# A change to a kernel

A Trainium2 kernel in raw Bass. Each change is traced through the code before it is run; then its result is given, and at the end why.

## The inputs

From the reference program:

~~~python
kernel_name = 'mk_recurrent_d2_jaxref_r8_56ee85'
~~~

The reference program's inputs, by name, type and shape:

~~~text
L0_attn_x: float32 [4, 1024, 128]
L0_attn_Wq: float32 [128, 128]
L0_attn_Wk: float32 [128, 128]
L0_attn_Wv: float32 [128, 128]
L0_attn_Wproj: float32 [128, 128]
L0_attn_lq1: float32 [8]
L0_attn_lk1: float32 [8]
L0_attn_lq2: float32 [8]
L0_attn_lk2: float32 [8]
L0_ffn_w_gate: float32 [352, 128]
L0_ffn_w_up: float32 [352, 128]
L0_ffn_w_down: float32 [128, 352]
L1_attn_Wq: float32 [128, 128]
L1_attn_Wk: float32 [128, 128]
L1_attn_Wv: float32 [128, 128]
L1_attn_Wo: float32 [128, 128]
L1_attn_norm_const: float32 [1, 16, 1, 1]
L1_ffn_wg: float32 [8, 128]
L1_ffn_w1: float32 [8, 256, 128]
L1_ffn_w3: float32 [8, 256, 128]
L1_ffn_w2: float32 [8, 128, 256]
~~~

## The kernel

This version passes the check below. Parts that the changes do not touch are left out, as marked.

~~~python
import math
from contextlib import ExitStack, contextmanager
import numpy as np
import concourse.bass as bass
from concourse import mybir
F32 = mybir.dt.float32
F16 = mybir.dt.float16
U32 = mybir.dt.uint32
ALU = mybir.AluOpType
ACT = mybir.ActivationFunctionType
AX = mybir.AxisListType
ds = bass.ds
P = 128
BATCH, T, C = 4, 1024, 128
TILES = BATCH * T // P
GT = 4
GROUPS = TILES // GT
GN = GT * P
HEADS0 = 8
SUB = 2 * HEADS0
HD = 8
QUADS = 4
PAIRS = QUADS // 2
RB = P // QUADS
KB = T // P
QC = 512
NQC = T // QC
INNER = 352
BLK = 16
ICH = [(0, 128), (128, 128), (256, 96)]
HEADS1 = 16
EXPERTS, EI = 8, 256
TB = T // P
FIRST, EARLIER = BATCH - 1, BATCH - 2
ROOM = BATCH * TB
PLACES = EXPERTS * (ROOM + 1)
SEEN = (FIRST * 2 * T + EXPERTS * (P - 1)) // P
ROW = C + 2
BODY = 6
TRIO = BODY // 2
BODIES = -(-((BATCH * 2 * T + EXPERTS * (P - 1)) // P) // BODY)
HELD = ((EARLIER * 2 * T - EXPERTS * (P - 1) + P - 1) // P) // BODY
WHOLE = ((FIRST * 2 * T - EXPERTS * (P - 1) + P - 1) // P) // TRIO
PARTS = 4
PARTS_OF = PARTS * EXPERTS
LISTS = (0, HELD * BODY, BODIES * BODY)
# ... lines 47 to 53 stand in the diff
LN_EPS = 1e-5
FP4_SLOPE = 2.0 ** 22 / 6.0
FP4_BASE = 2.0 ** 22 * 4.0 / 3.0
FP4_SHRINK = 1.0 - 2.0 ** -22
class Memory:
    pass
def bcast(ap, axis, n):
    wide = ap.unsqueeze(axis)
    shape = list(wide.shape)
    shape[axis] = n
    return wide.broadcast_to(shape)
def once(eng, sem, count):
    if not (isinstance(count, int) and count <= 0):
        eng.wait_ge(sem, count)
@contextmanager
def phase(nc, label, carried=()):
    sems = list(carried)
    with ExitStack() as ctx:
        def sb(name, cols, dt=F32):
            return ctx.enter_context(nc.sbuf_tensor(f"{label}_{name}", [P, cols], dt))[:, :]
        def bank(name, banks=1, dt=F32):
            return ctx.enter_context(nc.psum_tensor(f"{label}_{name}", [P, banks * (512 if dt == F32 else 1024)], dt))[:, :]
        def sem(name):
            sems.append(nc.alloc_semaphore(name=f"{label}_{name}"))
            return sems[-1]
        yield sb, bank, sem
        nc.clear_and_free_semaphores(sems)
        nc.all_engine_barrier()
def load_x(eng, io, m, b, start=0, end=KB):
    src = io["L0_attn_x"].rearrange("b (t p) c -> b p t c", p=P)[b]
    dst = m.x[:, b * T:(b + 1) * T].rearrange("p (t c) -> p t c", c=C)
    return eng.dma_start(dst[:, start:end], src[:, start:end])
def project_phase(nc, io, m):
    with phase(nc, "project") as (sb, bank, sem), ExitStack() as ctx:
        HQK = 2 * SUB
        stats, moments = sb("stats", GT * 6), sb("moments", GT * 2)
        sdev, rstd, pad = sb("sdev", GT), sb("rstd", GT), sb("pad", 1)
        xn = [sb(f"xn{i}", GN) for i in range(2)]
        xn_t = [sb(f"xn_t{i}", GN) for i in range(2)]
        sq = sb("qk_square", GT * HQK * HD)
        ssum, sroot, rrms = sb("qk_sum", GT * HQK), sb("qk_root", GT * HQK), sb("qk_rrms", GT * HQK)
# ... lines 95 to 134 left out
        part = [[x.rearrange("p (h s d) -> p h s d", s=4, d=HD) for x in pair] for pair in parts]
        rot_h = [x.rearrange("p (h d) -> p h d", d=HD) for x in rot]
        def rope(half, at):
            r = m.rope[:, half * GT * HD:(half + 1) * GT * HD].rearrange("p (t k) -> p t k", k=HD)
            return bcast(r[:, :, at:at + HD // 2], 2, 2 * HQK)
        def halves(x):
            return x.rearrange("p (t n d) -> p t n d", t=GT, d=HD // 2)
        def run(eng, body, after=lambda u: None):
            def turn(u, odd, inner=False):
                body(*[(u + d, (odd + d) % 2) if inner or 0 <= u + d < GROUPS else None for d in (2, 1, 0, -1)])
            for u in range(-2, 1):
                turn(u, u % 2)
                after(u)
            with eng.Fori(0, GROUPS // 2 - 2) as it:
                turn(2 * it + 1, 1, True)
                turn(2 * it + 2, 0, True)
            for u in range(GROUPS - 3, GROUPS + 1):
                turn(u, u % 2)
                after(u)
        def qk_home(group, q):
            g, odd = group
            dst = m.qk[:, ds((g - odd) * (QUADS * T) + q * 2 * T, 2 * T)].rearrange("p (w n) -> p w n", w=2)
# ... lines 157 to 160 left out
        def _(dve):
            def body(a, b, c, d):
# ... lines 163 to 169 left out
                if a:
                    g, odd = a
                    once(dve, normed, g)
# ... lines 173 to 177 left out
                    for j in range(GT):
                        ins = nc.vector.bn_stats(stats[:, 6 * j:6 * j + 6], m.x[:, ds(g * GN + j * P, P)])
# ... lines 180 to 185 left out
                if c:
                    g, odd = c
                    dve.wait_ge(turned, g + 1)
                    once(dve, k_low, g)
# ... lines 190 to 196 left out
                if a:
# ... lines 198 to 201 left out
                    once(dve, xn_saved[odd], (g - odd) * 8)
                    once(dve, x_turned, g - 1)
                    for j in range(GT):
                        ins = nc.vector.tensor_scalar(xn[odd][:, j * P:(j + 1) * P], m.x[:, ds(g * GN + j * P, P)],
# ... lines 206 to 229 left out
            def round_weights(start, end):
                for n in range(start, end):
# ... lines 232 to 273 left out
            run(dve, body, after)
        @block.sync
        def _(sp):
# ... lines 277 to 288 left out
            with sp.Fori(0, GROUPS // 2) as it:
                for half in range(2):
                    sp.wait_ge(normed, 2 * it + half + 1)
                    sp.dma_start(m.xn[:, ds((2 * it + half) * GN, GN)], xn[half]).then_inc(xn_saved[half], 16)
# ... lines 293 to 296 left out
        def _(pool):
# ... lines 298 to 309 left out
            nc.gpsimd.affine_select(out=m.ident, in_=m.ident, compare_op=ALU.not_equal, fill=1.0, base=0,
                                    pattern=[[-1, P]], channel_multiplier=1).then_inc(ident_made, 1)
            heads = m.block_mask.rearrange("p (h d) -> p h d", d=HD)
            nc.gpsimd.affine_select(out=heads, in_=heads, compare_op=ALU.is_ge, fill=0.0, base=0,
                                    pattern=[[-HD, HEADS1], [0, HD]], channel_multiplier=1).then_inc(const_made, 1)
            pool.wait_ge(const_made, 3)
            nc.gpsimd.affine_select(out=heads, in_=heads, compare_op=ALU.is_ge, fill=0.0, base=HD - 1,
                                    pattern=[[HD, HEADS1], [0, HD]], channel_multiplier=-1)
            run(pool, body)
        @block.scalar
        def _(act):
# ... lines 321 to 324 left out
            def body(a, b, c, d):
# ... lines 326 to 330 left out
                if b:
                    g, odd = b
                    for h in range(2):
# ... lines 334 to 337 left out
                        dst = m.v[:, ds((g - odd) * (T // 2), T)].rearrange("p (w t d) -> p t w d", w=PAIRS, d=C // PAIRS)
# ... lines 339 to 381 left out
            run(act, body, after)
        @block.tensor
        def _(pe):
# ... lines 385 to 387 left out
            def turn_quads(group, quads):
                g, odd = group
                for q in quads:
                    if q >= 2:
                        pe.wait_ge(qk_kept[q - 2], g + 1)
                    else:
                        once(pe, qk_kept[q + 2], g)
# ... lines 395 to 399 left out
            def body(a, b, c, d):
                if b:
# ... lines 402 to 405 left out
                    for h in range(2):
                        once(pe, half_normed[h], g)
                        once(pe, v_kept[h], g)
# ... lines 409 to 419 left out
                if a:
# ... lines 421 to 424 left out
                    once(pe, xt_kept, g)
# ... lines 426 to 443 left out
            def turn_weights(j):
                at = 0
                for src, rows, cols in jobs[j]:
                    ins = nc.tensor.transpose(ps_of[j][0:cols, at:at + rows], src, m.ident[0:rows, 0:rows])
                    at += rows
                ins.then_inc(w_turned, 1)
            pe.wait_ge(ident_made, 1)
            run(pe, body)
def chunk_units():
    units = []
    for qc in range(NQC):
        def seg(j, at=0):
            off = max(0, j * P - qc * QC)
            return j, off, at, QC - off
        first = qc * QC // P
        units += [(qc, [seg(j)]) for j in range(first + 1)]
        units += [(qc, [seg(first + 1), seg(first + 3, QC - P)]), (qc, [seg(first + 2)])]
# ... lines 461 to 490 left out
def normalise_heads(eng, m, u, rec, y):
    n = T // RB
    by_pair = y.rearrange("p (c w d) -> p c w d", w=PAIRS, d=2 * HD)
    for w in range(PAIRS):
        heads = m.ao[:, u * T + w * n * 2 * HD:u * T + (w + 1) * n * 2 * HD].rearrange("p (c d) -> p c d", d=2 * HD)
        ins = eng.tensor_tensor(by_pair[:, :, w], heads, bcast(rec[:, w * n:(w + 1) * n], 2, 2 * HD), ALU.mult)
    return ins
def attention_phase(nc, io, m):
    with phase(nc, "attend") as (sb, bank, sem), ExitStack() as ctx:
# ... lines 500 to 518 left out
        AO, NH = 2 * KB * RB, 2 * KB * RB // (2 * HD)
# ... lines 520 to 545 left out
        PERIOD = STEPS // GT
# ... lines 547 to 556 left out
        def at_tile(n, step, tick):
            i, rest = divmod(n - 4 * step - tick, 4 * PERIOD)
            return i if rest == 0 and 0 <= i < GT else None
        def run(eng, place):
            def body(it, first=False):
                for n in range(TICKS):
                    place(it, n)
                    if not first and n + TICKS <= LATE:
                        place(it - 1, n + TICKS)
            body(0, True)
            with eng.Fori(1, ITER - 1) as it:
                body(it)
            body(ITER - 1)
            for n in range(TICKS, LATE + 1):
                place(ITER - 1, n)
        block = ctx.enter_context(nc.Block())
        @block.sync
        def _(sp):
# ... lines 575 to 578 left out
            def clear(a):
                sp.dma_start(blank[ds(a, 1)].rearrange("a p r c -> (a p) r c"), bcast(zeros, 1, BLANK)).then_inc(slots_blank, 16)
            sp.wait_ge(zero_made, 1)
            with sp.Fori(1, ITER - 1) as it:
                for slot in range(2):
                    sp.wait_ge(s_made[NU - 1][1], 2 * it + slot + 1)
                    sp.dma_start(qk_slot[slot], m.qk[:, ds((2 * it + slot + 2) * 2 * T, 2 * T)]).then_inc(qk_staged[slot], 16)
# ... lines 586 to 591 left out
        def _(pool):
            def stage_v(it, slot):
                src = m.v[:, ds(it * AO, AO)].rearrange("p (j h d) -> p j h d", h=QUADS, d=2 * HD)
# ... lines 595 to 600 left out
            def mask(it, k):
                slot, u = divmod(k, NU)
                for pair in range(2):
                    pool.wait_ge(exp_made[u][pair], 2 * it + slot + 1)
                    pool.sem_inc(mask_go, 1)
                    for _, _, at, _ in UNITS[u][1]:
                        edge = probs(k, pair)[:, :, at:at + P]
                        ins = nc.gpsimd.affine_select(out=edge, in_=edge, compare_op=ALU.is_ge, fill=0.0, base=0,
                                                      pattern=[[0, 2], [1, P]], channel_multiplier=-1)
                    ins.then_inc(masked[u], 1)
            def square_heads(it):
                once(pool, head_var_made, it)
                pool.wait_ge(o_joined[NQC - 1], it + 1)
                ao = m.ao[:, ds(it * AO, AO)]
                nc.gpsimd.tensor_tensor(head_sq, ao, ao, ALU.mult).then_inc(head_squared, 1)
            def quad(it, slot, last=False, heads_of=None):
                for u, (qc, segs) in enumerate(UNITS):
                    k = slot * NU + u
                    if u == 3 and not last:
                        once(pool, pv_made[NU - 1], 2 * it + slot)
# ... lines 621 to 637 left out
            with pool.Fori(1, ITER - 1) as it:
# ... lines 639 to 647 left out
        def _(act):
            def exp(it, k, pair):
# ... lines 650 to 653 left out
                else:
                    once(act, pv_made[NU + u - PROBS // 2], 2 * it + slot)
# ... lines 656 to 659 left out
            def first_heads_dev(n):
                act.wait_ge(head_var_made, 2)
                once(act, first_rec_made, n)
# ... lines 663 to 676 left out
            run(act, place)
        @block.vector
        def _(dve):
            def divide_o(it, slot, qc):
# ... lines 681 to 686 left out
                if slot == 1:
                    dve.wait_ge(o_divided[qc], 2 * it + 2)
                    both = m.ao[:, ds(it * AO + qc * NOB * 2 * HD, NOB * 2 * HD)].rearrange("p (c d) -> p c d", d=2 * HD)
                    nc.vector.tensor_tensor(both, dst, o_scaled[qc].rearrange("p (c d) -> p c d", d=2 * HD),
                                            ALU.add).then_inc(o_joined[qc], 1)
            def round_x(it, part):
                ins = fp4_part(nc, dve, part, m.xn[:, ds(it * GN, GN)], x_buf, xq, 1e-12, xq_step, it + 1)
                if part == FP4_PARTS - 1:
                    ins.then_inc(xq_made, 1)
            def place(it, n):
# ... lines 697 to 702 left out
                if n == 1:
                    dve.wait_ge(x_turned, it + 1)
                    once(dve, up_made, 4 * it)
# ... lines 706 to 725 left out
                if (i := at_tile(n, DOWN + 1, 2)) is not None:
                    dve.wait_ge(ty_made, 4 * it + i + 1)
                    nc.vector.scalar_tensor_tensor(out=m.g0[:, ds(it * GN + i * P, P)], in0=ty, scalar=1.0, in1=ps_f[:, 0:P],
# ... lines 729 to 739 left out
                if n == LATE:
# ... lines 741 to 744 left out
                    nc.vector.tensor_reduce(m.head_var[:, ds(it * NH, NH)], head_sq.rearrange("p (n d) -> p n d", d=2 * HD),
# ... lines 746 to 751 left out
            run(dve, place)
        @block.tensor
        def _(pe):
            def wait_free(it, *use):
# ... lines 756 to 762 left out
                elif user[0] == "gate":
                    once(pe, h_made, 4 * it + user[1] + 1)
                else:
                    once(pe, exp_made[user[1] % NU][user[2]], 2 * it + user[1] // NU + 1)
# ... lines 767 to 776 left out
            def scores(it, k, pair):
                slot, u = divmod(k, NU)
                qc, segs = UNITS[u]
                first = isinstance(it, int) and it == 0
                qk = m.qk[:, slot * 2 * T:(slot + 1) * 2 * T] if first else qk_slot[slot]
                if u == 0:
                    once(pe, qk_staged[slot], 16 * it)
                wait_free(it, "scores", k, pair)
                dst = buffer("scores", k, pair)
                for j, off, at, cols in segs:
                    for s in range(2):
                        rows = slice(RB * (2 * pair + s), RB * (2 * pair + s + 1))
                        ins = nc.tensor.matmul(dst[:, s * QC + at:s * QC + at + cols], qk[rows, T + j * P:T + (j + 1) * P],
                                               qk[rows, qc * QC + off:(qc + 1) * QC], start=True, stop=True)
                ins.then_inc(s_made[u][pair], 1)
            def values(it, k):
# ... lines 793 to 796 left out
                if segs[0][0] == 0:
                    if qc >= 1:
                        pe.wait_ge(o_kept[qc - 1], 2 * it + slot + 1)
                    else:
                        once(pe, o_kept[NQC - 1], 2 * it + slot)
# ... lines 802 to 805 left out
                for j, off, at, cols in segs:
                    for s in range(QUADS):
                        ins = nc.tensor.matmul(ps_o[RB * s:RB * (s + 1), off:QC], v4[slot][:, j, s],
                                               probs(k, s // 2)[:, s % 2, at:at + cols],
                                               start=j == 0, stop=u in LAST and (j, off, at, cols) == segs[-1])
# ... lines 811 to 819 left out
            def turn_hidden(it, i):
                pe.wait_ge(hq_made, 4 * it + i + 1)
                once(pe, g_made, 4 * it + i)
# ... lines 823 to 831 left out
            def place(it, n):
                k, tick = divmod(n, 4)
                first = isinstance(it, int) and it == 0
                if k < STEPS:
                    alone = k % PERIOD == GATE
                    if n == 0 and not first:
                        turn_x(it)
                    if n == 4 * 2 + 2 and first:
# ... lines 840 to 853 left out
            run(pe, place)
# ... lines 855 to 862 left out
def load_tile(sp, m, s, t):
    return copy_tile(sp, m, s, sp.value_load(m.tile_place[0:1, ds(t, 1)], min_val=0, max_val=PLACES - 1))
def copy_tile(sp, m, s, place):
    src = m.slots.rearrange("(n p) c -> n p c", p=P)[ds(place, 1)].rearrange("a p c -> (a p) c")
    return sp.dma_start(m.x_pairs[s // TRIO][:, s % TRIO * ROW:(s % TRIO + 1) * ROW], src)
def scatter_rows(pool, m, rows, scattered):
    for t, c in rows:
        u, j = divmod(t, TB)
        pool.indirect_dma_start(m.slots, bass.IndirectOffsetOnAxis(m.slot_index[u][c][:, j:j + 1], 0),
                                m.rows[c][:, t * ROW:(t + 1) * ROW], None).then_inc(scattered, 16)
def linear_stage(nc, io, m, sb, bank, sem):
    HT = 2
    QKV = TB // HT
    NH = TB * HEADS0
# ... lines 877 to 888 left out
    LG = TB * EXPERTS
    order, logit, rest = (sb(n, LG) for n in ("expert_order", "logits", "logits_rest"))
# ... lines 891 to 893 left out
    before, earlier = sb("tokens_before", P), sb("parts_before", PARTS_OF * PARTS_OF)
    before16, ones16 = sb("tokens_before16", P, F16), sb("ones16", P, F16)
    tile_no, tile_nof = sb("tile_number_int", LIST, U32), sb("tile_number", LIST)
    own_no, own_nof = sb("own_number_int", 2, U32), sb("own_number", 2)
    tile_sel, tile_exp = sb("tile_select", 2 * PARTS_OF), sb("tile_expert", BODIES * BODY)
# ... lines 899 to 902 left out
    n_tiles, end, jump, step = (sb(n, PARTS_OF) for n in ("part_tiles", "part_end", "part_jump", "expert_step"))
    base = sb("part_base", PARTS_OF + 1)
    lead = [sb("lead", EXPERTS * EXPERTS), xt]
    tile_off = sb("tile_offset", LIST)
    digit, word, carry = sb("digit", BODIES * BODY), sb("body_word", BODIES), sb("carried_word", BODIES)
    after = sb("next_expert", BODIES, U32)
# ... lines 909 to 923 left out
    route, listed = sem("route"), sem("listed")
# ... lines 925 to 943 left out
    def run(eng, turn):
        for u in range(BATCH):
            turn(u, heads=u + 2 < BATCH, tokens=u + 1 < BATCH, result=u >= 1)
    def bank_pair(part):
        return c4[:, (part % 2) * HT:(part % 2 + 1) * HT]
    def sync(sp):
# ... lines 950 to 953 left out
        for u in range(BATCH):
            for h in range(2):
                sp.wait_ge(normed[h], u + 1)
            once(sp, end_normed, u)
            once(sp, row_copied, 16 * u)
            sp.dma_start(rows[1][:, u * TB:(u + 1) * TB, 0:C],
                         rows[0][:, u * TB:(u + 1) * TB, 0:C]).then_inc(row_copied, 16)
    def vector(dve):
        def head_rstd(u):
            dve.wait_ge(hdev_made, 1)
            at = slice(u * NH, (u + 1) * NH)
            nc.vector.reciprocal(hrstd[:, at], hdev[:, at]).then_inc(hrstd_made, 1)
        def turn_heads(u):
            dve.wait_ge(head_normed, u)
            once(dve, proj_made, u)
# ... lines 969 to 1003 left out
        def norm_terms(u):
            dve.wait_ge(sdev_made, u + 1)
            once(dve, normed[1], u)
# ... lines 1007 to 1027 left out
        def second_logits(u):
            then(nc.vector.scalar_tensor_tensor(out=rest, in0=hot1, scalar=-3.0e38, in1=logit, op0=ALU.mult, op1=ALU.add), u, 6)
            then(nc.vector.tensor_reduce(top2, grid(rest), AX.X, ALU.max), u, 7)
            for c, (a, b) in enumerate(((top1, top2), (top2, top1))):
                nc.vector.tensor_tensor(lead_of(c)[:, u * TB:(u + 1) * TB], a, b, ALU.subtract)
            then(nc.vector.tensor_tensor(grid(hot2), grid(rest), bcast(top2, 2, EXPERTS), ALU.is_equal), u, 8)
        def second_choice(u):
# ... lines 1035 to 1037 left out
            once(dve, rank_made, u)
# ... lines 1039 to 1042 left out
        def norm_qk(u, part):
# ... lines 1044 to 1046 left out
            if part == 0:
                once(dve, q_turned, u)
# ... lines 1049 to 1069 left out
        def next(ins, g, n):
            ins.then_inc(listed, 1)
            dve.wait_ge(listed, LIST_STEPS * g + n + 1)
# ... lines 1073 to 1086 left out
        def lead_parts(g):
# ... lines 1088 to 1090 left out
            next(nc.vector.tensor_tensor(base[:, 0:B].rearrange("p (s e) -> p s e", e=EXPERTS),
                                         until[:, 0:B].rearrange("p (s e) -> p s e", e=EXPERTS),
                                         bcast(first_base, 1, B // EXPERTS), ALU.add), g, 2)
            nc.vector.tensor_tensor(jump[:, 0:V], base[:, 1:V + 1], base[:, 0:V], ALU.subtract)
            before_of = earlier.rearrange("p (a b) -> p a b", b=PARTS_OF)[:, 0:V, 0:V]
            next(nc.vector.tensor_tensor(square(lead[g], V), before_of, bcast(n_tiles[:, 0:V], 1, V), ALU.mult), g, 3)
        def end_parts(g):
            V = PARTS_OF if g else EXPERTS
            nc.vector.tensor_tensor(jump[:, 0:V], jump[:, 0:V], n_tiles[:, 0:V], ALU.subtract)
            next(nc.vector.tensor_reduce(end[:, 0:V], square(lead[g], V), AX.X, ALU.add), g, 4)
        def code_tiles(g):
# ... lines 1102 to 1104 left out
            next(nc.vector.scalar_tensor_tensor(out=end[:, 0:V], in0=end[:, 0:V], scalar=-float(LISTS[g]),
                                                in1=n_tiles[:, 0:V], op0=ALU.add, op1=ALU.add), g, 5)
            sel, columns = tile_sel.rearrange("p (h v) -> p h v", h=2)[:, 0:g + 1, 0:V], code_in.rearrange("p (h c) -> p h c", h=2)
            for h in range(g + 1):
                ins = nc.vector.scalar_tensor_tensor(out=sel[:, h], in0=end[:, 0:V], scalar=own_nof[:, h:h + 1],
# ... lines 1110 to 1113 left out
        def place_tiles(g):
            at, width = slice(LISTS[g], LISTS[g + 1]), LISTS[g + 1] - LISTS[g]
# ... lines 1116 to 1121 left out
            nc.vector.scalar_tensor_tensor(out=tile_exp[:, at], in0=off, scalar=-16.0, in1=codes,
                                           op0=ALU.mult, op1=ALU.add)
            nc.vector.scalar_tensor_tensor(out=m.tile_place[:, at], in0=off, scalar=float(LISTS[g]),
                                           in1=tile_nof[:, 0:width], op0=ALU.add, op1=ALU.add).then_inc(lists_made, 1)
            dve.wait_ge(lists_made, g + 1)
        by_body = tile_exp.rearrange("p (b s) -> p b s", s=BODY)
# ... lines 1128 to 1130 left out
        def spell_words(g):
            lo, hi = LISTS[g] // BODY, LISTS[g + 1] // BODY
            at = slice(LISTS[g], LISTS[g + 1])
            word_step(nc.vector.scalar_tensor_tensor(out=tile_exp[:, at], in0=tile_exp[:, at], scalar=EXPERTS - 1.0, in1=digit[:, at],
                                                     op0=ALU.min, op1=ALU.mult), g, 1)
            nc.vector.tensor_reduce(word[:, lo:hi], by_body[:, lo:hi], AX.X, ALU.add)
            word_step(nc.vector.tensor_tensor(carry[:, lo:hi], by_body[:, lo:hi, BODY - 2], by_body[:, lo:hi, BODY - 1], ALU.add), g, 2)
            word_step(nc.vector.tensor_scalar(word[:, lo:hi], word[:, lo:hi], float(EXPERTS ** 2), None, ALU.mult), g, 3)
        def spell_bodies(g):
            lo, hi = LISTS[g] // BODY, LISTS[g + 1] // BODY
            one, last = max(lo, 1), max(lo - 1, 0)
            word_step(nc.vector.scalar_tensor_tensor(out=word[:, one:hi], in0=carry[:, one - 1:hi - 1],
                                                     scalar=float(EXPERTS) ** (2 - BODY), in1=word[:, one:hi],
# ... lines 1144 to 1146 left out
            word_step(nc.vector.tensor_scalar(after[:, last:hi - 1], after[:, last:hi - 1], 3 * (BODY + 2), None,
# ... lines 1148 to 1176 left out
        for i in range(BODY):
            nc.vector.memset(digit.rearrange("p (b s) -> p b s", s=BODY)[:, :, i], float(EXPERTS ** i))
# ... lines 1179 to 1183 left out
        nc.vector.memset(base[:, PARTS_OF:PARTS_OF + 1], float(EXPERTS * ROOM))
# ... lines 1185 to 1197 left out
        def turn(u, heads=True, tokens=True, result=True):
            first_choice(u)
            if result:
# ... lines 1201 to 1233 left out
        run(dve, turn)
# ... lines 1235 to 1237 left out
    def gpsimd(pool):
        def scatter(u, part):
# ... lines 1240 to 1246 left out
            pairs = [(u * TB + part, c) for c in range(2)]
            scatter_rows(pool, m, pairs, scattered[u])
        for c in range(2):
            nc.gpsimd.iota(m.rows[c].bitcast(U32).rearrange("p (t c) -> p t c", c=ROW)[:, :, C], pattern=[[2 * P, TILES]],
                           base=SPARE + c * P, channel_multiplier=1).then_inc(row_marked, 1)
        nc.gpsimd.memset(before, 1.0).then_inc(const_made, 1)
        nc.gpsimd.memset(earlier, 1.0).then_inc(const_made, 1)
        nc.gpsimd.iota(tile_no, pattern=[[1, LIST]], base=0, channel_multiplier=0)
        nc.gpsimd.iota(own_no, pattern=[[SQUARE, 2]], base=0, channel_multiplier=1).then_inc(numbers_made, 1)
        pool.wait_ge(const_made, 2)
        nc.gpsimd.affine_select(out=before, in_=before, compare_op=ALU.is_ge, fill=0.0, base=-1,
                                pattern=[[1, P]], channel_multiplier=-1).then_inc(const_made, 1)
        parts = earlier.rearrange("p (a b) -> p a b", b=PARTS_OF)
        nc.gpsimd.affine_select(out=parts, in_=parts, compare_op=ALU.is_ge, fill=0.0, base=-1,
                                pattern=[[1, PARTS_OF], [-1, PARTS_OF]], channel_multiplier=0).then_inc(const_made, 1)
# ... lines 1262 to 1264 left out
        def turn(u, heads=True, tokens=True, result=True):
# ... lines 1266 to 1271 left out
        run(pool, turn)
        pool.wait_ge(row_copied, 16 * BATCH)
        pool.wait_ge(index_made, BATCH)
    def scalar(act):
# ... lines 1276 to 1290 left out
        def square_qk(u, part):
# ... lines 1292 to 1294 left out
            else:
                once(act, nsum_made[QKV - 1], u)
# ... lines 1297 to 1315 left out
        def turn(u, heads=True, tokens=True, result=True):
            square_qk(u, 1)
            root_qk(u, 1)
            if result:
# ... lines 1320 to 1342 left out
        run(act, turn)
        nc.scalar.activation(warm, m.eps_ln, ACT.Tanh)
        return last
    def tensor(pe):
# ... lines 1347 to 1349 left out
        def project(u):
            once(pe, y_turned, u)
            once(pe, route, routed(u - 1, 0))
# ... lines 1353 to 1358 left out
        def turn_x(u):
            for h in range(2):
# ... lines 1361 to 1364 left out
                if h == 1:
                    once(pe, end_normed, u)
# ... lines 1367 to 1378 left out
        def project_qkv(u, part):
            if part >= 2:
                pe.wait_ge(qk_normed[part - 2], u + 1)
            else:
                once(pe, qk_normed[QKV + part - 2], u)
# ... lines 1384 to 1388 left out
        def count_ranks(u):
# ... lines 1390 to 1393 left out
            once(pe, s_kept, u)
# ... lines 1395 to 1400 left out
        def multiply_kv(u, part):
# ... lines 1402 to 1406 left out
            if part == 0:
                once(pe, s_kept, u)
# ... lines 1409 to 1432 left out
        def turn(u, heads=True, tokens=True, result=True):
            if tokens:
                project(u + 1)
            project_qkv(u, 1)
            if result:
                attend(u - 1)
            project_qkv(u, 2)
            count_ranks(u)
            project_qkv(u, 3)
            for part in range(QKV - 1):
                multiply_kv(u, part)
            if tokens:
                turn_x(u + 1)
                route_logits(u + 1)
            multiply_kv(u, QKV - 1)
            if tokens:
                project_qkv(u + 1, 0)
                stay_awake(2)
                multiply_kvo(u)
                stay_awake(3)
                turn_q(u)
        def last(what):
            if what == "multiplied":
                multiply_kvo(FIRST)
            if what == "turned":
                turn_q(FIRST)
            if what == "attended":
                attend(FIRST)
        run(pe, turn)
        return last
    stage = Memory()
    stage.sync, stage.vector, stage.gpsimd, stage.scalar, stage.tensor = sync, vector, gpsimd, scalar, tensor
    stage.lists_made, stage.words_made, stage.scattered, stage.w_loaded, stage.s_kept = (
        lists_made, words_made, scattered, w_loaded, s_kept)
    stage.wide = [*y, prod]
    stage.long = [qk, xt, v]
    stage.banks = [ps_c[:, i * 512:(i + 1) * 512] for i in range(4)] + [ps_f[:, 512:], ps_f[:, 0:512], ps_b[:, 0:512], ps_b[:, 512:]]
    return stage
def expert_stage(nc, io, out, m, L, sb, bank, sem):
    SB, APART = BODY, 2
    TT = 4
    HANDS, LINE = TILES // TT, 4
# ... lines 1475 to 1488 stand in the diff
    res = cut(m.g0, 0, (HANDS, TT * P))
    ps_h, ps_x = L.banks[0:3], L.banks[3:5]
    ps_y = L.banks[5:7]
    spare_made = sem("spare_made")
    share_made, weight_made = ([sem(f"{n}{i}") for i in range(2)] for n in ("share_made", "weight_made"))
    x_loaded = [sem(f"x_loaded{i}") for i in range(2)]
    x_turned = [sem(f"x_turned{i}") for i in range(SB)]
# ... lines 1496 to 1502 stand in the diff
            "y_loaded", "summed", "ty_made", "gated", "scaled", "stored"))
    send_go = sem("send_go")
    y_v = m.outputs[SPARE:SPARE + 2 * BATCH * T].rearrange("(n p) c -> p n c", p=P)
    out_v = out.rearrange("b (t p) c -> p (b t) c", p=P)
    by_tile = lambda x: x.rearrange("p (t c) -> p t c", c=C)
    x_tile = lambda s: x_in[s // TRIO][:, s % TRIO * ROW:s % TRIO * ROW + C]
    choice = lambda k, w: y_in[k % LINE].rearrange("p (t w c) -> p t w c", w=2, c=C)[:, :, w]
    tile = lambda x, k, j: x[k % LINE][:, j * P:(j + 1) * P]
    tokens = lambda x, k: x[:, k * TT * P:(k + 1) * TT * P]
    def nth(b, s):
        return SB * b + s + 1
    def experts(eng, b):
        word = eng.value_load(m.body_experts[0:1, ds(b, 1)], min_val=0, max_val=EXPERTS ** (SB + 3) - 1)
        known = {}
        def expert(i):
            if i not in known:
# ... lines 1519 to 1530 stand in the diff
            pairs(b)
        for n in range(AMID):
            b = BODIES - AMID + n
            pairs(b, end=b == BODIES - 1, part=n)
        rest(BODIES - 1)
    def hand_at(part, s, late):
        k, rest = divmod(BODY * part + s - late, 2) if part is not None else (-1, 0)
        return k if rest == 0 and 0 <= k < 2 * AMID else None
    ends = range(2 * AMID, HANDS)
    def sync(sp):
        def load_next(b, of=(0, 1)):
            for i in of:
                places = [sp.value_load(m.tile_place[0:1, ds(BODY * (b + 1) + s, 1)], min_val=0, max_val=PLACES - 1)
                          for s in range(TRIO * i, TRIO * i + TRIO)]
                sp.wait_ge(x_turned[TRIO * i + TRIO - 1], b + 1)
                sp.wait_ge(goal_kept[i], b + 1)
                sp.wait_ge(share_made[i], b + 1)
                for j in range(TRIO):
                    copy_tile(sp, m, TRIO * i + j, places[j]).then_inc(x_loaded[i], 16)
        def load_y(k):
            once(sp, summed[k % LINE], k // LINE)
            sp.dma_start(by_tile(y_in[k % LINE]), y_v[:, 2 * k * TT:2 * (k + 1) * TT]).then_inc(y_loaded[k % LINE], 16)
        def store(k):
            sp.wait_ge(res_made[k], 1)
            sp.dma_start(out_v[:, k * TT:(k + 1) * TT], by_tile(res[k])).then_inc(stored[k % LINE], 16)
        OLD = SEEN // BODY
        def rows_of(u):
            sp.wait_ge(L.scattered[u], 16 * 2 * TB)
        for u in range(EARLIER):
            rows_of(u)
        sp.wait_ge(L.lists_made, 1)
        for s in range(BODY):
            load_tile(sp, m, s, s).then_inc(x_loaded[s // TRIO], 16)
        load_next(0)
        with sp.Fori(1, HELD - 1) as b:
            load_next(b)
        sp.wait_ge(L.lists_made, 2)
        rows_of(EARLIER)
        with sp.Fori(HELD - 1, WHOLE // 2 - 1) as b:
            load_next(b)
        load_next(WHOLE // 2 - 1, of=(0,))
        rows_of(FIRST)
        load_next(WHOLE // 2 - 1, of=(1,))
# ... lines 1574 to 1588 stand in the diff
        for i in range(2):
            sp.wait_ge(x_loaded[i], 16 * TRIO * BODIES)
        for k in range(LINE):
# ... lines 1592 to 1606 stand in the diff
        scatter_rows(pool, m, [(FIRST * TB + j, c) for j in range(SOON) for c in range(2)], L.scattered[FIRST])
        later = [(t, c) for t in range(FIRST * TB + SOON, TILES) for c in range(2)]
        for b in range(EARLY):
            for i in range(2):
# ... lines 1611 to 1617 stand in the diff
        send(BODIES - 1, 0)
        add_x(1)
        send(BODIES - 1, 1)
        add_x(2)
    def vector(dve, list_rest):
        def activate(b, s):
            c = s % 3
            dve.wait_ge(th_made, nth(b, s))
            nc.vector.scalar_tensor_tensor(out=silu[c], in0=th[c], scalar=1.0, in1=ps_h[c][:, 0:EI], op0=ALU.add,
                                           op1=ALU.mult).then_inc(silu_made, 1)
# ... lines 1628 to 1637 stand in the diff
        def keep_y(b, s):
# ... lines 1639 to 1650 stand in the diff
            nc.vector.tensor_tensor(by_tile(y_sum[k % LINE]), choice(k, 0), choice(k, 1), ALU.add).then_inc(summed[k % LINE], 1)
        def finish(k):
            dve.wait_ge(ty_made[k % LINE], k // LINE + 1)
            nc.vector.scalar_tensor_tensor(out=y_sum[k % LINE], in0=ty[k % LINE], scalar=1.0, in1=y_sum[k % LINE], op0=ALU.add,
                                           op1=ALU.mult).then_inc(gated[k % LINE], 1)
            dve.wait_ge(gated[k % LINE], k // LINE + 1)
            nc.vector.scalar_tensor_tensor(out=res[k], in0=y_sum[k % LINE], scalar=0.125, in1=tokens(m.s1, k),
                                           op0=ALU.mult, op1=ALU.mult).then_inc(scaled[k % LINE], 1)
            if k >= ADDED:
                dve.wait_ge(scaled[k % LINE], k // LINE + 1)
                nc.vector.tensor_tensor(res[k], res[k], tokens(m.x, k), ALU.add).then_inc(res_made[k], 1)
        def pairs(b, first=False, end=False, part=None):
            for s in range(SB):
                if s % TRIO == 0:
                    keep_goal(b, s // TRIO)
                activate(b, s)
                if isinstance(b, int) and b < APART:
                    list_rest(b, s)
                if s % TRIO == 1:
                    weigh(b, s // TRIO)
                if s >= 2:
                    keep_y(b, s - 2)
                elif not first:
                    keep_y(b - 1, SB + s - 2)
                if (k := hand_at(part, s, 4)) is not None:
                    sum_choices(k)
                if (k := hand_at(part, s, 6)) is not None and k < 2 * AMID - 1:
                    finish(k)
        def rest(b):
            for s in (SB - 2, SB - 1):
                keep_y(b, s)
            finish(2 * AMID - 1)
            for k in ends[::2]:
# ... lines 1684 to 1690 stand in the diff
            nc.scalar.activation(x_t[s % 3], ps_x[s % 2][:, 0:P], ACT.Copy).then_inc(xt_kept, 1)
        def keep_w(b, s, expert):
            once(act, h_made, nth(b, s - 3))
            nc.scalar.activation(w_now[s % 3], m.w13[:, ds(expert * (2 * EI), 2 * EI)], ACT.Copy).then_inc(w_kept, 1)
        def share_out(b, i):
            act.wait_ge(x_loaded[i], 16 * TRIO * (b + 1))
            once(act, weight_made[i], b)
            nc.scalar.activation(share[i], x_in[i].rearrange("p (j c) -> p j c", c=ROW)[:, :, C + 1], ACT.Tanh,
                                 scale=0.5).then_inc(share_made[i], 1)
        def gate(k):
            act.wait_ge(summed[k % LINE], k // LINE + 1)
            nc.scalar.activation(ty[k % LINE], y_sum[k % LINE], ACT.Tanh, scale=0.125).then_inc(ty_made[k % LINE], 1)
        def pairs(b, first=False, end=False, part=None):
            expert = experts(act, b)
            for s in range(SB):
                if s % TRIO == 0:
                    share_out(b, s // TRIO)
                act.wait_ge(h_made, nth(b, s))
                nc.scalar.activation(th[s % 3], ps_h[s % 3][:, 0:EI], ACT.Tanh, scale=0.5).then_inc(th_made, 1)
                if s + 2 < SB:
                    keep_x(b, s + 2)
                elif not end:
                    keep_x(b + 1, s + 2 - SB)
                if s + 3 < SB:
                    keep_w(b, s + 3, expert(s + 5))
                elif not end:
                    if s + 3 == SB:
                        ahead = experts(act, b + 1)
                    keep_w(b + 1, s + 3 - SB, ahead(s + 5 - SB))
                if first and s == 0:
                    last("turned")
                if first and s == 1:
                    last("kept")
                if (k := hand_at(part, s, 5)) is not None:
                    gate(k)
        def rest(b):
            for k in ends[::2]:
                gate(k), gate(k + 1)
        for s in range(2):
            keep_x(0, s)
        act.wait_ge(L.w_loaded, 32)
        act.wait_ge(L.words_made, WORD_STEPS)
        first = experts(act, 0)
        keep_w(0, 0, first(2))
        last("multiplied")
        for s in range(1, 3):
            keep_w(0, s, first(s + 2))
        run(act, pairs, rest, listed=HELD - 2, known=lambda: act.wait_ge(L.words_made, 2 * WORD_STEPS))
    def tensor(pe, last):
        def turn_x(b, s):
            if s % TRIO == 0:
                pe.wait_ge(x_loaded[s // TRIO], 16 * TRIO * (b + 1))
            once(pe, xt_kept, nth(b, s - 2))
            nc.tensor.transpose(ps_x[s % 2][:, 0:P], x_tile(s), m.ident).then_inc(x_turned[s], 1)
        def up(b, s):
            pe.wait_ge(xt_kept, nth(b, s))
            pe.wait_ge(w_kept, nth(b, s))
            once(pe, a_made, nth(b, s - 3))
# ... lines 1749 to 1752 left out
        def down(b, s, expert):
            pe.wait_ge(a_made, nth(b, s))
            once(pe, y_kept, nth(b, s - 2))
            for c in range(2):
                ins = nc.tensor.matmul(ps_y[s % 2][:, 0:P], act_e[s % 3][:, c * P:(c + 1) * P],
                                       m.w2[:, ds(expert * EI + c * P, P)], start=c == 0, stop=c == 1)
            ins.then_inc(y_made, 1)
        def pairs(b, first=False, end=False, part=None):
            expert = experts(pe, b)
            for s in range(SB):
                if s >= 1:
                    up(b, s)
                if s + 2 < SB:
                    turn_x(b, s + 2)
                elif not end:
                    turn_x(b + 1, s + 2 - SB)
                if first and s == 0:
                    last("turned")
                if first and s == 1:
                    last("attended")
                if first and s == 3:
                    pe.wait_ge(L.s_kept, BATCH)
                if s >= 2:
                    down(b, s - 2, expert(s))
                elif not first:
                    down(b - 1, SB + s - 2, expert(s))
            if not end:
                up(b + 1, 0)
        def rest(b):
            expert = experts(pe, b)
            for s in (SB - 2, SB - 1):
                down(b, s, expert(s + 2))
# ... lines 1785 to 1790 left out
        run(pe, pairs, rest, known=lambda: pe.wait_ge(L.words_made, 2 * WORD_STEPS))
# ... lines 1792 to 1795 left out
def routed_phase(nc, io, out, m):
    with phase(nc, "routed") as (sb, bank, sem), ExitStack() as ctx:
        def named(make, stage):
            return lambda name, *rest: make(f"{stage}_{name}", *rest)
        L = linear_stage(nc, io, m, *(named(f, "linear") for f in (sb, bank, sem)))
# ... lines 1801 to 1823 left out
def build(nc, io, out):
    with ExitStack() as ctx:
        def sb(name, cols, dt=F32, ctx=ctx):
            return ctx.enter_context(nc.sbuf_tensor(name, [P, cols], dt))[:, :]
        m = Memory()
        m.slots = nc.dram_tensor("slots", (PLACES * P, ROW), F32, kind="Internal").ap()
        m.outputs = nc.dram_tensor("expert_outputs", (SPARE + 2 * BATCH * T, C), F32, kind="Internal").ap()
# ... lines 1831 to 1850 left out
        m.slot_index = [[sb(f"slot_index{u}_{c}", TB, U32) for c in range(2)] for u in range(BATCH)]
        m.tile_place = sb("tile_place", BODIES * BODY, U32)
        m.x_pairs = [sb(f"x_pairs{i}", TRIO * ROW) for i in range(2)]
        m.body_experts = sb("body_experts", BODIES, U32)
# ... lines 1855 to 1890 left out
~~~

## The check

Each version is built for the chip and then run in the instruction-level simulator with its race detector on. The run must end, and the outputs must be finite and agree with the reference within bounds. A version can fail by a data race, a semaphore race, a deadlock, NaN or inf, wrong values, a read of memory that it has not written, or a refusal by the build. The simulator fills memory that was never written with NaN and refuses most reads of bytes that still belong to an earlier tile. The race detector takes semaphore waits and drains, with what follows from them, as order. Queue order serves between TensorE's matmuls and transposes, except in the row-tile case below; on another engine it does not order a compute instruction's write after an earlier compute instruction's read, whatever the distance. It also counts as data races, when nothing orders them, two engines on one PSUM bank and 32-partition quadrant, reads included; two matmuls from different row tiles of one tiling mode into one bank and quadrant; and two Pool instructions in which different Q7 cores both read or both write the same 16 partitions, the cores being counted from each operand's start partition. A wait on an engine's compute instruction covers its earlier compute instructions. Most reads of SBUF or PSUM bytes last written under another tensor's name are refused, padding included.

## Change 1, to the kernel above

~~~diff
--- before.py
+++ after.py
@@ -47,7 +47,7 @@
 LIST = LISTS[2] - LISTS[1]
 SOON = 3
 BLANK = 11
-SPARE = BODY * P
+SPARE = 2 * BODY * P
 ROUND_MAGIC = 1.5 * 2.0 ** 23
 LAMBDA_INIT = 0.8 - 0.6 * math.exp(-0.3 * 4)
 RMS_EPS = float(np.finfo(np.float32).eps)
@@ -1475,14 +1475,15 @@
     AMID = 2
     EARLY = WHOLE * TRIO // BODY - 1
     ADDED = 3
+    PLACED = 4
     share, weight = ([sb(f"{n}{i}", TRIO) for i in range(2)] for n in ("share", "weight"))
     x_in = m.x_pairs
     cut = lambda x, at, n: [x[:, at + i * n[1]:at + (i + 1) * n[1]] for i in range(n[0])]
     th, silu, act_e, y_out = (cut(x, 0, (3, EI)) if n == 3 else cut(x, 0, (2, TRIO * P)) for x, n in zip(L.wide, (3, 3, 3, 2)))
+    y_out += cut(sb("y_out", 2 * TRIO * P), 0, (2, TRIO * P))
     w_now = cut(m.y_t, 0, (2, 2 * EI)) + cut(m.att_w, 0, (1, 2 * EI))
     x_t = cut(L.wide[2], 3 * EI, (2, P)) + cut(L.wide[3], 2 * TRIO * P, (1, P))
-    goal, spare = sb("goal", BODIES * BODY, U32), sb("spare_row", BODY, U32)
-    goal_now = [sb(f"goal_now{i}", TRIO, U32) for i in range(2)]
+    goal, spare = sb("goal", BODIES * BODY, U32), sb("spare_row", PLACED * TRIO, U32)
     y_in = cut(m.ao, 0, (LINE, 2 * TT * P))
     y_sum = cut(L.long[0], 0, (LINE, TT * P))
     ty = cut(L.long[1], 0, (LINE // 2, TT * P)) + cut(L.long[2], 0, (LINE // 2, TT * P))
@@ -1496,7 +1497,7 @@
     xt_kept, w_kept, h_made, th_made, silu_made, a_made, y_made, y_kept = (
         sem(n) for n in (
             "xt_kept", "w_kept", "h_made", "th_made", "silu_made", "a_made", "y_made", "y_kept"))
-    goal_kept, goal_set, y_sent = ([sem(f"{n}{i}") for i in range(2)] for n in ("goal_kept", "goal_set", "y_sent"))
+    goal_kept, y_sent = ([sem(f"{n}{i}") for i in range(k)] for n, k in (("goal_kept", 2), ("y_sent", PLACED)))
     res_made = [sem(f"res_made{k}") for k in range(HANDS)]
     y_loaded, summed, ty_made, gated, scaled, stored = (
         [sem(f"{n}{k}") for k in range(LINE)] for n in (
@@ -1519,12 +1520,10 @@
                 known[i] = (word >> (3 * i)) & (EXPERTS - 1)
             return known[i]
         return expert
-    def run(eng, pairs, rest, apart=1, listed=HELD - 1, known=lambda: None):
+    def run(eng, pairs, rest, listed=HELD - 1, known=lambda: None):
         pairs(0, first=True)
-        for b in range(1, apart):
-            pairs(b)
-        if apart < listed:
-            with eng.Fori(apart, listed) as b:
+        if listed > 1:
+            with eng.Fori(1, listed) as b:
                 pairs(b)
         known()
         with eng.Fori(listed, BODIES - AMID) as b:
@@ -1574,15 +1573,15 @@
         with sp.Fori(WHOLE // 2, OLD + 1) as b:
             load_next(b)
         load_next(OLD + 1, of=(0,))
-        for i in range(2):
-            sp.wait_ge(y_sent[i], 16 * TRIO * ((-(-SEEN // TRIO) + 1 - i) // 2))
+        for i in range(PLACED):
+            sp.wait_ge(y_sent[i], 16 * TRIO * ((-(-SEEN // TRIO) + PLACED - 1 - i) // PLACED))
         load_y(0), load_y(1)
         load_next(OLD + 1, of=(1,))
         load_y(2), load_y(3)
         load_y(4), load_y(5)
         store(0), store(1)
-        for i in range(2):
-            sp.wait_ge(y_sent[i], 16 * TRIO * BODIES)
+        for i in range(PLACED):
+            sp.wait_ge(y_sent[i], 16 * TRIO * 2 * BODIES // PLACED)
         load_y(6), load_y(7)
         for k in range(2, HANDS):
             store(k)
@@ -1592,15 +1591,17 @@
             sp.wait_ge(y_loaded[k], 16 * HANDS // LINE)
             sp.wait_ge(stored[k], 16 * HANDS // LINE)
     def prepare(pool):
-        nc.gpsimd.iota(spare, pattern=[[P, BODY]], base=0, channel_multiplier=1).then_inc(spare_made, 1)
+        nc.gpsimd.iota(spare, pattern=[[P, PLACED * TRIO]], base=0, channel_multiplier=1).then_inc(spare_made, 1)
     def gpsimd(pool):
         def send(b, i):
-            pool.wait_ge(goal_set[i], b + 1)
+            n = 2 * b + i
+            pool.wait_ge(goal_kept[i], b + 1)
             for j in range(TRIO):
+                at = BODY * b + TRIO * i + j
                 pool.wait_ge(y_kept, nth(b, TRIO * i + j))
                 pool.sem_inc(send_go, 1)
-                pool.indirect_dma_start(m.outputs, bass.IndirectOffsetOnAxis(goal_now[i][:, j:j + 1], 0),
-                                        y_out[i][:, j * P:(j + 1) * P], None).then_inc(y_sent[i], 16)
+                pool.indirect_dma_start(m.outputs, bass.IndirectOffsetOnAxis(goal[:, at:at + 1], 0),
+                                        y_out[n % PLACED][:, j * P:(j + 1) * P], None).then_inc(y_sent[n % PLACED], 16)
         def add_x(k):
             pool.wait_ge(scaled[k % LINE], k // LINE + 1)
             nc.gpsimd.tensor_tensor(res[k], res[k], tokens(m.x, k), ALU.add).then_inc(res_made[k], 1)
@@ -1611,7 +1612,7 @@
                 n = 2 * b + i
                 scatter_rows(pool, m, later[n * len(later) // (2 * EARLY):(n + 1) * len(later) // (2 * EARLY)], L.scattered[FIRST])
                 send(b, i)
-        with pool.Fori(EARLY, BODIES - 1) as b:
+        for b in range(EARLY, BODIES - 1):
             for i in range(2):
                 send(b, i)
         add_x(0)
@@ -1628,10 +1629,11 @@
             dve.wait_ge(silu_made, nth(b, s))
             nc.vector.tensor_tensor(act_e[c], silu[c], ps_h[c][:, EI:2 * EI], ALU.mult).then_inc(a_made, 1)
         def keep_goal(b, i):
+            n = (2 * b + i) % PLACED
             dve.wait_ge(x_loaded[i], 16 * TRIO * (b + 1))
             nc.vector.tensor_tensor(goal[:, ds(BODY * b + TRIO * i, TRIO)],
                                     x_in[i].bitcast(U32).rearrange("p (j c) -> p j c", c=ROW)[:, :, C],
-                                    spare[:, TRIO * i:TRIO * (i + 1)], ALU.max).then_inc(goal_kept[i], 1)
+                                    spare[:, TRIO * n:TRIO * (n + 1)], ALU.max).then_inc(goal_kept[i], 1)
         def weigh(b, i):
             dve.wait_ge(share_made[i], b + 1)
             nc.vector.tensor_scalar(weight[i], share[i], 1.0, None, ALU.add).then_inc(weight_made[i], 1)
@@ -1639,12 +1641,10 @@
             dve.wait_ge(y_made, nth(b, s))
             if s % TRIO == 0:
                 i = s // TRIO
-                once(dve, y_sent[i], 16 * TRIO * b)
-                dve.wait_ge(goal_kept[i], b + 1)
-                nc.vector.tensor_tensor(goal_now[i], goal[:, ds(BODY * b + TRIO * i, TRIO)], spare[:, TRIO * i:TRIO * (i + 1)],
-                                        ALU.max).then_inc(goal_set[i], 1)
+                n = 2 * b + i
+                once(dve, y_sent[n % PLACED], 16 * TRIO * (n // PLACED))
             dve.wait_ge(weight_made[s // TRIO], b + 1)
-            nc.vector.tensor_scalar(y_out[s // TRIO][:, s % TRIO * P:(s % TRIO + 1) * P], ps_y[s % 2][:, 0:P],
+            nc.vector.tensor_scalar(y_out[(2 * b + s // TRIO) % PLACED][:, s % TRIO * P:(s % TRIO + 1) * P], ps_y[s % 2][:, 0:P],
                                     weight[s // TRIO][:, s % TRIO:s % TRIO + 1], None, ALU.mult).then_inc(y_kept, 1)
         def sum_choices(k):
             dve.wait_ge(y_loaded[k % LINE], 16 * (k // LINE + 1))
@@ -1684,7 +1684,13 @@
                 sum_choices(k), sum_choices(k + 1)
                 finish(k), finish(k + 1)
         dve.wait_ge(spare_made, 1)
-        run(dve, pairs, rest, apart=APART)
+        pairs(0, first=True)
+        for b in range(1, BODIES - AMID):
+            pairs(b)
+        for n in range(AMID):
+            b = BODIES - AMID + n
+            pairs(b, end=b == BODIES - 1, part=n)
+        rest(BODIES - 1)
     def scalar(act, last):
         def keep_x(b, s):
             act.wait_ge(x_turned[s], b + 1)
~~~

### Trace

Step 1. The hunks in order.
- `SPARE` goes from 768 to 1536 rows: the front of `m.outputs`, the row marks and `y_v`.
- `PLACED = 4`. `y_out` gains two fresh SBUF slices, `spare` becomes 12 columns, and `goal_now` is dropped.
- `goal_set` is dropped and `y_sent` becomes four semaphores.
- `run` loses `apart`.
- The sync waits on `y_sent` get new counts, in two places.
- The `spare` iota has 12 columns.
- `send` waits on `goal_kept`, reads its offsets from `goal`, and uses slot `n % PLACED`.
- The later Pool loop becomes a Python loop.
- `keep_goal` picks its spare columns by `n`.
- `keep_y` loses the `goal_now` write and its `goal_kept` wait, and gets a new `y_sent` wait and slot.
- The Vector engine unrolls all bodies in Python.

Step 2. Constants. BODIES = ceil(71/6) = 12, since 9208 // 128 = 71. HELD = 25 // 6 = 4. WHOLE = 41 // 3 = 13. EARLY = 39 // 6 - 1 = 5. SEEN = 7160 // 128 = 55, and OLD = 9. Groups n = 2b + i run from 0 to 23.

Step 3. Do the spare rows still lie outside the real rows? The iota gives 128*col + p for col 0 to 11, so 0 to 1535. Marks start at `base=SPARE + c * P`, so 1536 upward, the last being 1536 + 31*256 + 128 + 127 = 9727. `m.outputs` has 1536 + 8192 = 9728 rows, and `y_v` starts at SPARE. The max against spare keeps real marks and replaces blank ones. The values are far below 2^24, so fp32 arithmetic is exact. All bounds hold.

Step 4. Buffers. `y_out` is a list from `cut`, so `+=` gives four entries, each 384 columns. Slots 0 and 1 are `L.wide[3]` columns 0 to 767, and `x_t`'s third slice starts at 768, so it is untouched. Slots 2 and 3 are a new tensor of 768 fp32 columns, 3072 bytes. `spare` adds 24 bytes and `goal_now` frees 24. The full SBUF total cannot be formed because many allocations are left out. The semaphore count is unchanged: `goal_set` had two, and `y_sent` gains two.

Step 5. Is the data of slot n % 4 overwritten while a DMA reads it? `keep_y` waits `y_sent[n % PLACED], 16 * TRIO * (n // PLACED)`. For n = 0 to 3 the count is 0, so `once` skips it. For n = 4 it is slot 0 at 48, met only by all three DMAs of n = 0. For n = 13 it is slot 1 at 144, after n = 1, 5 and 9. For n = 23 it is slot 3 at 240, after five groups. `send` increments the same index `n % PLACED`. The wait stands at s = 0 and s = 3, before the first write of the group, so the other two tiles follow it.

Step 6. Can increments of different groups mix on one semaphore? The Trainium skill's DMA page warns that two DMAs sharing a semaphore can fill each other's count. Here a group's three share it and every wait asks for the full 48. Group n + 4 is issued only after its `y_kept`, which follows the Vector wait for group n's completion. So no later group can stand in for an earlier one, for the sync waits either.

Step 7. Offsets. `send(b, i)` reads `goal[:, at:at + 1]` with at = 6b + 3i + j. The writer is `keep_goal(b, i)` on columns 6b + 3i to +2, incrementing `goal_kept[i]` once per body. The Pool wait is b + 1, so the column is written. Each column is written once, hence nothing overwrites it during a DMA. With b an int in both Pool loops, `at` is static. At n = 23 the last column is 71, and `goal` has 72.

Step 8. Are two scatters able to hit one spare row? Group n uses spare columns 3*(n % 4) to +2. `keep_goal` computes n as `(2 * b + i) % PLACED`, with b always an int on the Vector engine now, and `send` uses the same residue for its slot. Four outstanding groups have disjoint rows. Groups n and n + 4 share rows, and step 6 orders them. Real rows are marked uniquely. Had spare been kept at 6 columns, groups n and n + 2 would meet; they do not here.

Step 9. Sync counts. ceil(55/3) = 19 groups, n = 0 to 18. The expression (19 + 3 - i) // 4 gives 5, 5, 5, 4, and slots 0 to 3 hold 5, 5, 5, 4 of those groups. The final count is 48 * 24 // 4 = 288, six groups per slot. Both sets match, and every semaphore is waited to its end before the phase clears it.

Step 10. Deadlock around the end? `load_y(0)` needs groups up to 18, body 9's first half, kept in `pairs(9)`. The Pool reaches send 18 without `add_x`. `sum_choices(0)` is in `pairs(10)` at s = 4, after `keep_goal(10, 0)`, which `load_next(OLD + 1, of=(0,))` needs. `add_x(0)` waits on `finish(0)` in `pairs(11)` at s = 0. Only sends 22 and 23 come after it, and the Vector waits in `keep_y(11, ...)` need groups 18 and 19. No cycle forms; the Vector waits are looser than before.

Step 11. What else hung on the removed waits? The old `goal_kept` wait ordered the read of `goal` on the Vector engine, and that read is gone. `weight[i]` is rewritten by `weigh(b, i)` after reads in `keep_y`. `weigh(b, 0)` at s = 1 follows the `silu_made` wait of `activate(b, 1)`, an own-engine completion later than `keep_y(b - 1, 2)`. `weigh(b, 1)` at s = 4 likewise follows `keep_y(b - 1, 5)`, issued at s = 1. So that order never came from the removed lines. The PSUM reads in `keep_y` still wait `y_made`, and PE waits `y_kept`.

Step 12. Control flow. The Vector sequence is 0, then 1 to 9, then 10 and 11 with parts 0 and 1, then `rest(11)`. `list_rest` runs for b = 0 and 1 as before, because `b < APART` stops b = 2 onward. For ACT, listed = 2 gives Fori(1, 2) and Fori(2, 10); for PE listed = 3. Pool sends 0 to 4 in the early loop, 5 to 10 next, and 11 at the end. Each group is sent once.

Step 13. Operands. The iota, max and tensor_scalar keep their engines and memories; the weight pointer is SBUF fp32 and the input PSUM. `spare_made` is awaited before the first `keep_goal`. The new `y_out` bytes are written by `keep_y` before `send`, under `y_kept`.

Step 14. Weighing. No fault was found. The riskiest new access is the rewrite of a `y_out` slot and its spare rows with up to four groups in flight; `once(dve, y_sent[n % PLACED], 16 * TRIO * (n // PLACED))` closes it. The remaining doubt is 3 KiB of SBUF in an unseen total. The forecast is that it passes.

Verdict before the run: it passes the check (chance of passing: 86 in 100).

### Result

The version passed the check. It also gave the right result on a Trainium2 chip.

## Why change 1 passed

A near version failed with a semaphore race:

~~~text
SemaphoreRace: DVE (I-5135) waits for semaphore $204 routed_expert_y_sent0 >= 48, which can be met by Pool (I-5985) (incremented it to 16), Pool (I-5990) (incremented it to 32), Pool (I-5995) (incremented it to 48) and also by Pool (I-6023) (incremented it to 64), Pool (I-6028) (incremented it to 80), Pool (I-6033) (incremented it to 96): on hardware the wait may pass after either.
~~~

From that version to this one (the hunks that bear on the fault; one other is left out):

~~~diff
--- before.py
+++ after.py
@@ -48,5 +48,5 @@
 SOON = 3
 BLANK = 11
-SPARE = BODY * P
+SPARE = 2 * BODY * P
 ROUND_MAGIC = 1.5 * 2.0 ** 23
 LAMBDA_INIT = 0.8 - 0.6 * math.exp(-0.3 * 4)
@@ -1476,4 +1476,5 @@
     EARLY = WHOLE * TRIO // BODY - 1
     ADDED = 3
+    PLACED = 4
     share, weight = ([sb(f"{n}{i}", TRIO) for i in range(2)] for n in ("share", "weight"))
     x_in = m.x_pairs
@@ -1483,5 +1484,5 @@
     w_now = cut(m.y_t, 0, (2, 2 * EI)) + cut(m.att_w, 0, (1, 2 * EI))
     x_t = cut(L.wide[2], 3 * EI, (2, P)) + cut(L.wide[3], 2 * TRIO * P, (1, P))
-    goal, spare = sb("goal", BODIES * BODY, U32), sb("spare_row", BODY, U32)
+    goal, spare = sb("goal", BODIES * BODY, U32), sb("spare_row", PLACED * TRIO, U32)
     y_in = cut(m.ao, 0, (LINE, 2 * TT * P))
     y_sum = cut(L.long[0], 0, (LINE, TT * P))
@@ -1497,5 +1498,5 @@
         sem(n) for n in (
             "xt_kept", "w_kept", "h_made", "th_made", "silu_made", "a_made", "y_made", "y_kept"))
-    goal_kept, y_sent = ([sem(f"{n}{i}") for i in range(2)] for n in ("goal_kept", "y_sent"))
+    goal_kept, y_sent = ([sem(f"{n}{i}") for i in range(k)] for n, k in (("goal_kept", 2), ("y_sent", PLACED)))
     res_made = [sem(f"res_made{k}") for k in range(HANDS)]
     y_loaded, summed, ty_made, gated, scaled, stored = (
@@ -1575,6 +1574,6 @@
             load_next(b)
         load_next(OLD + 1, of=(0,))
-        for i in range(2):
-            sp.wait_ge(y_sent[i], 16 * TRIO * ((-(-SEEN // TRIO) + 1 - i) // 2))
+        for i in range(PLACED):
+            sp.wait_ge(y_sent[i], 16 * TRIO * ((-(-SEEN // TRIO) + PLACED - 1 - i) // PLACED))
         load_y(0), load_y(1)
         load_next(OLD + 1, of=(1,))
@@ -1582,6 +1581,6 @@
         load_y(4), load_y(5)
         store(0), store(1)
-        for i in range(2):
-            sp.wait_ge(y_sent[i], 16 * TRIO * BODIES)
+        for i in range(PLACED):
+            sp.wait_ge(y_sent[i], 16 * TRIO * 2 * BODIES // PLACED)
         load_y(6), load_y(7)
         for k in range(2, HANDS):
@@ -1593,7 +1592,8 @@
             sp.wait_ge(stored[k], 16 * HANDS // LINE)
     def prepare(pool):
-        nc.gpsimd.iota(spare, pattern=[[P, BODY]], base=0, channel_multiplier=1).then_inc(spare_made, 1)
+        nc.gpsimd.iota(spare, pattern=[[P, PLACED * TRIO]], base=0, channel_multiplier=1).then_inc(spare_made, 1)
     def gpsimd(pool):
         def send(b, i):
+            n = 2 * b + i
             pool.wait_ge(goal_kept[i], b + 1)
             for j in range(TRIO):
@@ -1602,5 +1602,5 @@
                 pool.sem_inc(send_go, 1)
                 pool.indirect_dma_start(m.outputs, bass.IndirectOffsetOnAxis(goal[:, at:at + 1], 0),
-                                        result(b, i)[:, j * P:(j + 1) * P], None).then_inc(y_sent[i], 16)
+                                        y_out[n % PLACED][:, j * P:(j + 1) * P], None).then_inc(y_sent[n % PLACED], 16)
         def add_x(k):
             pool.wait_ge(scaled[k % LINE], k // LINE + 1)
@@ -1630,8 +1630,9 @@
             nc.vector.tensor_tensor(act_e[c], silu[c], ps_h[c][:, EI:2 * EI], ALU.mult).then_inc(a_made, 1)
         def keep_goal(b, i):
+            n = (2 * b + i) % PLACED
             dve.wait_ge(x_loaded[i], 16 * TRIO * (b + 1))
             nc.vector.tensor_tensor(goal[:, ds(BODY * b + TRIO * i, TRIO)],
                                     x_in[i].bitcast(U32).rearrange("p (j c) -> p j c", c=ROW)[:, :, C],
-                                    spare[:, TRIO * i:TRIO * (i + 1)], ALU.max).then_inc(goal_kept[i], 1)
+                                    spare[:, TRIO * n:TRIO * (n + 1)], ALU.max).then_inc(goal_kept[i], 1)
         def weigh(b, i):
             dve.wait_ge(share_made[i], b + 1)
@@ -1641,7 +1642,8 @@
             if s % TRIO == 0:
                 i = s // TRIO
-                once(dve, y_sent[i], 16 * TRIO * (b - 1))
+                n = 2 * b + i
+                once(dve, y_sent[n % PLACED], 16 * TRIO * (n // PLACED))
             dve.wait_ge(weight_made[s // TRIO], b + 1)
-            nc.vector.tensor_scalar(result(b, s // TRIO)[:, s % TRIO * P:(s % TRIO + 1) * P], ps_y[s % 2][:, 0:P],
+            nc.vector.tensor_scalar(y_out[(2 * b + s // TRIO) % PLACED][:, s % TRIO * P:(s % TRIO + 1) * P], ps_y[s % 2][:, 0:P],
                                     weight[s // TRIO][:, s % TRIO:s % TRIO + 1], None, ALU.mult).then_inc(y_kept, 1)
         def sum_choices(k):
~~~

The rule: a wait must not be reachable by a different set of increments. The message applies it, and the Trainium skill's DMA page asks for one semaphore per in-flight slot, not one per stream.

The near version already had four `y_out` slots, but only two semaphores. Its wait `once(dve, y_sent[i], 16 * TRIO * (b - 1))` is skipped for bodies 0 and 1, so both bodies' sends for one half can be in flight on one semaphore. At body 2 the Vector engine waits for 48, meant for body 0's three scatters. Body 1's three also count there, and the message lists both triples (16 to 48, then 64 to 96). Since each scatter's increments arrive as engines finish, 48 does not show that body 0's slot is free.

Here `y_sent` has `PLACED` members. `send` increments `y_sent[n % PLACED]`, and `keep_y` waits for `16 * TRIO * (n // PLACED)` before any tile of group n is kept. Group n + 4 cannot be sent before group n is complete, so only group 0 can supply the 48 that group 4 awaits. The sync counts, 5, 5, 5, 4 groups and then six each, follow the same slots.

Twelve `spare` columns also separate the blank rows of four outstanding groups. The near version's six let groups n and n + 2 share rows; that fault alone was not run.

The trace in hindsight. The forecast was right. Steps 5 and 6 decided it: each slot has its own semaphore, and group n + 4 is issued only after group n's full 48, which is the property the near version lacked. Step 8 closed the second hazard, shared spare rows. The counts recomputed: 12 bodies, 24 groups, waits of 48, 144 and 240, final 288, last mark 9727 of 9728 rows.

Step 4 rested on left-out allocations for the SBUF total; the successful build and chip run settle that the extra 3072 bytes fit.

To carry over. When buffers for outgoing DMAs are deepened so that more groups are in flight, check that the completion semaphores, their wait counts and any shared dummy destination rows are split by the same slot index.
